# A change to a kernel

A Trainium2 kernel in raw Bass. Each change is traced through the code before it is run; then its result is given, and at the end why.

## The inputs

From the reference program:

~~~python
kernel_name = 'mk_flamingo_gated_d2_seqx_r8_4b49d9'
~~~

The reference program's inputs, by name, type and shape:

~~~text
x: float32 [8, 128, 128]
ctx_1024: float32 [8, 128, 128]
g_xattn: float32 [2]
g_ffn: float32 [2]
L0_xattn_wq: float32 [128, 128]
L0_xattn_bq: float32 [128]
L0_xattn_wk: float32 [128, 128]
L0_xattn_bk: float32 [128]
L0_xattn_wv: float32 [128, 128]
L0_xattn_bv: float32 [128]
L0_xattn_wo: float32 [128, 128]
L0_xattn_bo: float32 [128]
L0_ffn_Wg: float32 [16, 128]
L0_ffn_W1: float32 [16, 128, 128]
L0_ffn_b1: float32 [16, 128]
L0_ffn_W2: float32 [16, 128, 128]
L0_ffn_b2: float32 [16, 128]
L0_ffn_W3: float32 [16, 128, 128]
L0_ffn_b3: float32 [16, 128]
L1_xattn_Wq: float32 [128, 128]
L1_xattn_bq: float32 [128]
L1_xattn_Wk: float32 [128, 128]
L1_xattn_bk: float32 [128]
L1_xattn_Wv: float32 [128, 128]
L1_xattn_bv: float32 [128]
L1_ffn_weight: float32 [128, 128]
L1_ffn_aux_weight1: float32 [128, 128]
L1_ffn_aux_weight2: float32 [128, 128]
L1_ffn_bias: float32 [128]
~~~

## The kernel

This version passes the check below. Parts that the changes do not touch are left out, as marked.

~~~python
import numpy as np
import concourse.bass as bass
from concourse import mybir
from contextlib import ExitStack
F32 = mybir.dt.float32
F32R = mybir.dt.float32r
BF16 = mybir.dt.bfloat16
F16 = mybir.dt.float16
U32 = mybir.dt.uint32
ALU = mybir.AluOpType
ACT = mybir.ActivationFunctionType
AX = mybir.AxisListType.X
P = 128
D = 128
B = 8
HALVES = 2
HB = B // HALVES
HT = HB * P
T = B * P
H = 16
HD = D // H
E = 16
G = 4
EG = E // G
EPS = 1e-5
ROUTE_SCALE = 2.5
BIG = 3.0e38
TAKEN = 3.3e38
A_WK, A_WQ, A_ID, A_COL = 0, D, 2 * D, 3 * D
A_W = 3 * D + 4
(W_V, W_O, W_Q1, W_K1, W_F, W_A1, W_A2, W_G, W_LOW) = (0, 256, 384, 512, 640, 768, 896, 1024, 1024 + E)
B_W = W_LOW + G * G
Q_PARTS = (0, 0, 0, 1, 1, 2)
K_PARTS = (0, 1, 2, 0, 1, 0)
MAX_ROW = HD * len(Q_PARTS)
TWO_ONES = 0x3F803F80
GROUPS = 4
GH = H // GROUPS
NG = B * GROUPS
ST_LAG = 9
AV_LAG = ST_LAG + 3
VC = 3 * HD + 1
RING = 4
SETS = (range(0, HB), range(HB, HB + 2), range(HB + 2, B))
STEPS = NG + AV_LAG + GROUPS
EARLY = 2
CHUNKS = ((0, 2), (2, 5), (5, 10), (10, 16))
STEP_EXP = 42
STEP_N2 = 32
HRING = 4
WEB = 4
AHEAD = 2
def flamingo(nc, x, ctx_t, w_a, w_b, rows, gates, b2, w_big, b_cols, out):
    scale0 = float(HD) ** -0.5
    scale1 = float(D) ** -0.5
    web_dram = nc.dram_tensor("web_dram", [E, T], F32, kind="Internal").ap()
    stack = ExitStack()
    with stack:
        def sb(name, shape, dt=F32):
            return stack.enter_context(nc.sbuf_tensor(name, shape, dt))
        def sem(name):
            return stack.enter_context(nc.semaphore(name))
        def set_seqs(k):
            return slice(SETS[k].start, SETS[k].stop)
        def set_tok(k):
            return slice(SETS[k].start * P, SETS[k].stop * P)
        def set_cols(k):
            return slice(0, len(SETS[k]) * P)
        def norm_range(norm, k):
            return seqs_range(k) if norm == 2 else SETS[k]
        def flat(ap):
            return ap.rearrange("p b t -> p (b t)")
        x0 = sb("x0", [P, B, D])
# ... lines 74 to 80 left out
        ctx_sb = sb("ctx_sb", [P, T])
        wa = sb("wa", [P, A_W])
        wb = sb("wb", [P, B_W])
        row_sb = sb("row_sb", [P, 4 * D])
        gate_sb = sb("gate_sb", [P, 4])
        tg = sb("tg", [P, 4])
# ... lines 87 to 93 left out
        var_eps = sb("var_eps", [P, B])
        rstd = sb("rstd", [P, B])
        minus_half = sb("minus_half", [P, B])
        identb = sb("identb", [P, P], BF16)
# ... lines 98 to 102 left out
        k1_t = sb("k1_t", [P, T])
# ... lines 104 to 110 left out
        wf = sb("wf", [P, 2, D])
# ... lines 112 to 123 left out
        with ExitStack() as first:
            def once(name, shape, dt=F32):
                return first.enter_context(nc.sbuf_tensor(name, shape, dt))
# ... lines 127 to 143 left out
        den1 = sb("den1", [P, 2, B])
        ps = stack.enter_context(nc.psum_tensor("ps", [P, 8, 512], F32))
        ident = wa[:, A_ID:A_ID + P]
        x_in, ctx_in, wa_in, wb_in, row_in, gate_in, b2_in, bcol_in = (
            sem(n) for n in ("x_in", "ctx_in", "wa_in", "wb_in", "row_in", "gate_in", "b2_in", "bcol_in"))
        rows_in = [sem(f"rows_in{n}") for n in range(4)]
        negm_in = [sem(f"negm_in{n}") for n in range(2)]
        web_in = [sem(f"web_in{n}") for n in range(WEB)]
# ... lines 152 to 154 left out
        vec = sem("vec")
        vec_u = sem("vec_u")
        pads, pools_ready = sem("pads"), sem("pools_ready")
        var_ready, rstd_ready, xn_ready, xn_tr, xn_t_ready = (
            sem(n) for n in ("var_ready", "rstd_ready", "xn_ready", "xn_tr", "xn_t_ready"))
        proj_ready, part1, rest_ready, part2, part3 = (
            sem(n) for n in ("proj_ready", "part1", "rest_ready", "part2", "part3"))
        v_proj, v_evac, v_part1, v_rest, v_part2, v_done = (
            sem(n) for n in ("v_proj", "v_evac", "v_part1", "v_rest", "v_part2", "v_done"))
        k1_proj, k1_evac, wf_mm, wf_evac, tg_ready, identb_ready, xb_ready, bcol_ready = (
            sem(n) for n in ("k1_proj", "k1_evac", "wf_mm", "wf_evac", "tg_ready", "identb_ready", "xb_ready",
                             "bcol_ready"))
# ... lines 167 to 181 left out
        def wait(eng, s, count):
            if not isinstance(count, int) or count > 0:
                eng.wait_ge(s, count)
        def tok(b):
            return slice(b * P, (b + 1) * P)
        def half(h):
            return slice(h * HT, (h + 1) * HT)
        def seqs(h):
            return slice(h * HB, (h + 1) * HB)
        def seqs_range(h):
            return range(h * HB, (h + 1) * HB)
        def w_of(e):
            if isinstance(e, int) and e < EARLY:
                return w_first[:, e:e + 1, :]
            return w_rest[:, bass.ds(e - EARLY, 1), :]
        def by_vec(j):
            return j % GROUPS == GROUPS - 1
        def wait_p2(eng, j):
            if j >= 0:
                if by_vec(j):
                    eng.wait_ge(p2_vec, j // GROUPS + 1)
                else:
                    eng.wait_ge(p2_pool, j - j // GROUPS + 1)
        def t_before_negm(b):
            return b + max(0, b - 3)
        def t_before_o(b):
            return min(B, b + 4) + b
        NORMS = [(2, 0), (2, 1), (3, 0), (4, 0), (3, 1), (3, 2), (4, 1), (4, 2)]
        def norm_count(norm, h):
            return NORMS.index((norm, h)) + 1
        def stage_bank(stage, k):
            n = ("experts", "norm 3", "queries", "scores", "probabilities", "values", "norm 4", "last").index(stage)
            return (6, 0, 2)[k] + n % 2
        def norm_bank(norm, h):
            return (0, 6)[h] if norm == 2 else stage_bank(f"norm {norm}", h)
        def gate_bank(h):
            return (1, 7)[h]
        def wts_bank(h):
            return (0, 6)[h]
        block = stack.enter_context(nc.Block())
        @block.sync
        def _(sp):
            sp.dma_start(x0[:, :, :], x.rearrange("b t d -> t b d")).then_inc(x_in, 16)
            sp.dma_start(ctx_sb[:, :], ctx_t).then_inc(ctx_in, 16)
            sp.dma_start(wa[:, :], w_a).then_inc(wa_in, 16)
            sp.dma_start(wb[:, :], w_b).then_inc(wb_in, 16)
            sp.dma_start(row_sb[:, :], rows.partition_broadcast(P)).then_inc(row_in, 16)
            sp.dma_start(gate_sb[:, :], gates.partition_broadcast(P)).then_inc(gate_in, 16)
            for n in range(4):
                dst, terms = (qs, Q_PARTS) if n % 2 else (ks, K_PARTS)
                sp.wait_ge(pads, n + 1)
                for part, ready in enumerate((part1, part2, part3)):
                    sp.wait_ge(ready, n + 1)
                    for r, term in enumerate(terms):
                        if term == part:
                            sp.dma_start(dst[r * HD:(r + 1) * HD, :, half(n // 2)],
                                         parts[n][:, part, :]).then_inc(rows_in[n], 16)
            sp.dma_start(b2_sb[:, :], b2).then_inc(b2_in, 16)
            sp.dma_start(bcol[:, :, 1:3], b_cols).then_inc(bcol_in, 16)
            def bring_weights(c):
                lo, hi = CHUNKS[c]
                dst = w_first if c == 0 else w_rest[:, lo - EARLY:hi - EARLY, :]
                sp.dma_start(dst, w_big[:, lo:hi, :]).then_inc(raw_in[c], 16)
            sp.wait_ge(v_proj, 4)
            sp.wait_ge(k1_proj, 2)
            bring_weights(0)
            for b in range(B):
                sp.wait_ge(t_evac, t_before_negm(b) + 1)
                sp.dma_start(qs[MAX_ROW:MAX_ROW + 2, :, tok(b)], negm_rows[:, b % 2, :]).then_inc(negm_in[b % 2], 16)
            def store_weights(h):
                sp.wait_ge(wt_evac, h + 1)
                sp.dma_start(web_dram[:, half(h)], wt_t[:, half(h)]).then_inc(wt_out, 16)
                sp.wait_ge(wt_out, 16 * (h + 1))
            def spread(u, e, s, h):
                wait(sp, mult_done, u - (WEB - 1))
                sp.dma_start(web[:, s, :], web_dram[bass.ds(e, 1), half(h)].partition_broadcast(P))\
                    .then_inc(web_in[s], 16)
            sp.wait_ge(st_ready, NG)
            bring_weights(1)
            store_weights(0)
            for s in range(WEB):
                spread(s, s, s, 0)
            bring_weights(2)
            bring_weights(3)
            with sp.Fori(WEB, E - WEB + 1, WEB) as e:
                for s in range(WEB):
                    spread(e + s, e + s, s, 0)
            store_weights(1)
            with sp.Fori(0, E - WEB + 1, WEB) as e:
                for s in range(WEB):
                    spread(e + (E + s), e + s, s, 1)
            out_t = out.rearrange("b t d -> t b d")
            for k in range(len(SETS)):
                sp.wait_ge(x4_done, k + 1)
                sp.dma_start(out_t[:, set_seqs(k), :], x4[:, set_seqs(k), :]).then_inc(out_done, 16)
            sp.wait_ge(out_done, 16 * len(SETS))
        @block.gpsimd
        def _(pool):
            pool.memset(minus_half[:, :], -0.5).then_inc(pools_ready, 1)
            pool.memset(ks[:, :, 0:HT].bitcast(U32), TWO_ONES).then_inc(pads, 1)
            pool.memset(qs[:, :, 0:HT].bitcast(U32), 0).then_inc(pads, 1)
            pool.wait_ge(pools_ready, 1)
            pool.wait_ge(var_ready, 1)
            pool.tensor_tensor(rstd[:, :], var_eps[:, :], minus_half[:, :], ALU.pow).then_inc(rstd_ready, 1)
            pool.memset(ks[:, :, HT:T].bitcast(U32), TWO_ONES).then_inc(pads, 1)
            pool.memset(qs[:, :, HT:T].bitcast(U32), 0).then_inc(pads, 1)
            pool.memset(v_parts[:, :, VC - 1:VC], 1.0).then_inc(pools_ready, 1)
            for h in range(HALVES):
                hv = slice(h * HB * H, (h + 1) * HB * H)
                vf = flat(xn[:, seqs(h), :]).rearrange("p (n d) -> p n d", d=HD)
                pool.wait_ge(v_part1, h + 1)
                pool.tensor_tensor(vf, vf, v_parts[:, hv, 2 * HD:3 * HD], ALU.subtract).then_inc(v_rest, 1)
                pool.wait_ge(v_part2, h + 1)
                pool.tensor_tensor(v_parts[:, hv, 0:HD], vf, v_parts[:, hv, HD:2 * HD], ALU.subtract).then_inc(v_done, 1)
            def root(norm, k):
                bs = norm_range(norm, k)
                pool.wait_ge(var_ready, 1 + norm_count(norm, k))
                pool.tensor_tensor(rstd[:, bs.start:bs.stop], var_eps[:, bs.start:bs.stop],
                                   minus_half[:, bs.start:bs.stop], ALU.pow).then_inc(rstd_ready, 1)
            def split13(e):
                pool.wait_ge(w_hi, e + 1)
                pool.tensor_tensor(wl[:, bass.ds(e, 1), 0:2 * D], w_of(e)[:, :, 0:2 * D],
                                   wh[:, bass.ds(e, 1), 0:2 * D].bitcast(F32), ALU.subtract).then_inc(w13_lo, 1)
            for j in range(NG):
                if j == STEP_N2 - ST_LAG:
                    root(2, 0)
                if j in (NG - 6, NG - 2):
                    split13(0 if j == NG - 6 else 1)
                if not by_vec(j):
                    pool.wait_ge(exp_done, j + 1)
                    wait(pool, av_done, j - RING + 1)
                    pool.tensor_tensor(p2[:, j % RING, :], pe[:, j % RING, :], p1[:, j % RING, :],
                                       ALU.subtract).then_inc(p2_pool, 1)
            def weight(u, s, w):
                pool.wait_ge(web_in[w], (u - w) * (16 // WEB) + 16)
                pool.wait_ge(h0_done, u + 1)
                if not isinstance(u, int) or u >= HRING:
                    pool.wait_ge(lo_done[s], u - HRING + 2 - s)
                pool.tensor_tensor(hw[:, w, :], h0[:, s, :], web[:, w, :], ALU.mult).then_inc(mult_done, 1)
            def low_h(u, w):
                pool.wait_ge(hi_done, u + 1)
                pool.tensor_tensor(hl[:, w, :], hw[:, w, :], hh[:, w, :].bitcast(F32),
                                   ALU.subtract).then_inc(lo_done[1], 2)
            for u in range(2 * E):
                if EARLY <= u + AHEAD < E:
                    split13(u + AHEAD)
                if u >= 4 and u % 2 == 0:
                    low_h(u - 3, (u - 3) % HRING)
                weight(u, u % 2, u % WEB)
                if u == 1:
                    root(2, 1)
                if u == E + 5:
                    root(3, 0)
            for norm, k in NORMS[3:]:
                root(norm, k)
        @block.scalar
        def _(act):
            act.wait_ge(gate_in, 16)
            act.activation(tg[:, :], gate_sb[:, :], ACT.Tanh).then_inc(tg_ready, 1)
            act.wait_ge(wa_in, 16)
            act.activation(identb[:, :], ident, ACT.Copy).then_inc(identb_ready, 1)
            def first_part(n):
                col = A_COL + (1 - n % 2)
                act.wait_ge(proj_ready, n + 1)
                act.activation(parts[n][:, 0, :], ps[:, n, :], ACT.Identity, bias=wa[:, col:col + 1]).then_inc(part1, 1)
            def second_part(n):
                act.wait_ge(rest_ready, n + 1)
                act.activation(parts[n][:, 1, :], rest[:, n % 2, :], ACT.Copy).then_inc(part2, 1)
            for h in range(HALVES):
                first_part(2 * h)
                act.wait_ge(xn_tr, h + 1)
                act.activation(xn_t[:, half(h)], ps[:, 4 + h, :], ACT.Copy).then_inc(xn_t_ready, 1)
                second_part(2 * h)
                first_part(2 * h + 1)
                second_part(2 * h + 1)
            act.wait_ge(pools_ready, 2)
            for h in range(HALVES):
                hv = slice(h * HB * H, (h + 1) * HB * H)
                vf = flat(xn[:, seqs(h), :]).rearrange("p (n d) -> p n d", d=HD)
                act.wait_ge(v_evac, 2 * h + 2)
                act.activation(v_parts[:, hv, 2 * HD:3 * HD], vf, ACT.Copy).then_inc(v_part1, 1)
                act.wait_ge(v_rest, h + 1)
                act.activation(v_parts[:, hv, HD:2 * HD], vf, ACT.Copy).then_inc(v_part2, 1)
            for h in range(HALVES):
                act.wait_ge(k1_proj, h + 1)
                act.activation(k1_t[:, half(h)], ps[:, 4 + h, :], ACT.Identity,
                               bias=wa[:, A_COL + 3:A_COL + 4]).then_inc(k1_evac, 1)
            for n in range(2):
                act.wait_ge(wf_mm, n + 1)
                act.activation(wf[:, n, :], ps[:, 7, 0:D], ACT.Copy).then_inc(wf_evac, 1)
            act.wait_ge(bcol_in, 16)
            act.activation(bcol[:, :, 0:1], bcol[:, :, 1:2], ACT.Copy, scale=0.5).then_inc(bcol_ready, 1)
            act.wait_ge(b2_in, 16)
            act.activation(b2_twice[:, :], b2_sb[:, :], ACT.Copy, scale=2.0).then_inc(b2_ready, 1)
            def norm_out(norm, k):
                bs = norm_range(norm, k)
                columns, src = slice(bs.start * P, bs.stop * P), ps[:, norm_bank(norm, k), 0:len(bs) * P]
                act.wait_ge(xn_tr, HALVES + norm_count(norm, k))
                if norm == 2:
                    act.activation(xh[:, columns], src, ACT.Copy)
                act.activation(xn_t[:, columns], src, ACT.Copy).then_inc(xn_t_ready, 1)
            def gate_exponential(h):
                act.wait_ge(gate_evac, h + 1)
                act.activation(sg[:, seqs(h), :], raw[:, seqs(h), :], ACT.Exp, scale=-1.0).then_inc(gate_exp, 1)
            def high_w(e):
                if isinstance(e, int):
                    act.wait_ge(raw_in[[e < hi for lo, hi in CHUNKS].index(True)], 16)
                act.activation(wh[:, bass.ds(e, 1), :], w_of(e), ACT.Copy).then_inc(w_hi, 1)
            def high_h(u):
                w = u % HRING
                act.wait_ge(mult_done, u + 1)
                wait(act, w2_done, u - (HRING - 1))
                act.activation(hh[:, w, :], hw[:, w, :], ACT.Copy).then_inc(hi_done, 1)
            def first_product(u, e, s):
                act.wait_ge(a_ready, u + 1)
                wait(act, h0_done, u - 1)
                act.activation(a1[:, s, :], ps[:, s, :], ACT.Identity,
                               bias=bcol[:, bass.ds(e, 1), 1:2].rearrange("p e o -> p (e o)"))
                act.activation(th[:, s, :], ps[:, s, :], ACT.Tanh, scale=0.5,
                               bias=bcol[:, bass.ds(e, 1), 0:1].rearrange("p e o -> p (e o)")).then_inc(act_t, 1)
            act.wait_ge(rows_in[2], 16 * len(K_PARTS))
            act.wait_ge(rows_in[3], 16 * len(Q_PARTS))
            for step in range(STEPS):
                if step == STEP_N2 + 2:
                    norm_out(2, 0)
                if step == STEP_N2 + 4:
                    gate_exponential(0)
                if step in (STEP_EXP - 6, STEP_EXP - 4):
                    high_w(0 if step == STEP_EXP - 6 else 1)
                j = step - ST_LAG
                if 0 <= j < NG:
                    act.wait_ge(st_ready, j + 1)
                    wait_p2(act, j - RING)
                    act.activation(pe[:, j % RING, :], ps[:, 2 + j % 2, :], ACT.Exp, scale=scale0)
                    wait(act, av_done, j - RING + 1)
                    act.activation(p1[:, j % RING, :], ps[:, 2 + j % 2, :], ACT.Exp, scale=scale0).then_inc(exp_done, 1)
                if step % GROUPS == 1:
                    b = step // GROUPS - 1
                    if 0 <= b < B:
# ... lines 421 to 423 left out
                        act.activation(negm_rows[:, b % 2, :], ps[0:2 * H, 6, 0:P // 2].bitcast(BF16),
                                       ACT.Copy).then_inc(t_evac, 1)
                    b = step // GROUPS - 4
                    if 0 <= b < B:
# ... lines 428 to 434 left out
            def y_out(k):
                h, first = divmod(SETS[k].start, HB)
                act.wait_ge(w2_done, E * (h + 1))
                act.activation(y_t[:, set_tok(k)], ps[:, 4 + h, first * P:(first + len(SETS[k])) * P],
                               ACT.Copy).then_inc(y_evac, 1)
            def queries(k):
                act.wait_ge(q1_mm, k + 1)
                act.activation(q1_t[:, set_tok(k)], ps[:, stage_bank("queries", k), set_cols(k)], ACT.Identity,
                               bias=wa[:, A_COL + 2:A_COL + 3]).then_inc(q1_evac, 1)
            def exponentials(k):
                act.wait_ge(negm1_done, k + 1)
                for i, b in enumerate(SETS[k]):
                    e = act.activation(pr[:, b, :], ps[:, stage_bank("scores", k), tok(i)], ACT.Exp, scale=scale1,
                                       bias=negm1[:, 1, b:b + 1], accum_out=den1[:, 0, b:b + 1])
                e.then_inc(p_done, 1)
            def last_tanh(k):
                act.wait_ge(f_add, k + 1)
                act.activation(fft[:, set_seqs(k), :], ff[:, set_seqs(k), :], ACT.Tanh).then_inc(f_tanh, 1)
# ... lines 453 to 487 left out
        @block.tensor
        def _(pe_):
            def norm_turn(norm, k):
                pe_.wait_ge(xn_ready, HALVES + norm_count(norm, k))
                turn_sequences(norm_range(norm, k), norm_bank(norm, k))
            def gate_scores(h):
                pe_.wait_ge(xn_t_ready, HALVES + norm_count(2, h))
                for i in range(HB):
                    m = pe_.matmul(ps[:, gate_bank(h), i * E:(i + 1) * E], xn_t[:, tok(h * HB + i)],
                                   wb[:, W_G:W_G + E], start=True, stop=True)
                m.then_inc(gate_mm, 1)
            def turn_weights(h):
                pe_.wait_ge(wts_ready, h + 1)
                pe_.wait_ge(low_done, h + 1)
                for i in range(HB):
                    t = pe_.transpose(ps[0:E, wts_bank(h), tok(i)], wts[:, h * HB + i, :], ident)
                t.then_inc(wts_tr, 1)
            def turn_sequences(bs, bank):
                for i, b in enumerate(bs):
                    t = pe_.transpose(ps[:, bank, tok(i)], xn[:, b, :], ident)
                t.then_inc(xn_tr, 1)
            pe_.wait_ge(ctx_in, 16)
            pe_.wait_ge(wa_in, 16)
            for h in range(HALVES):
                pe_.matmul(ps[:, 2 * h, :], wa[:, A_WK:A_WK + D], ctx_sb[:, half(h)], start=True,
                           stop=True).then_inc(proj_ready, 1)
                pe_.wait_ge(xn_ready, h + 1)
                turn_sequences(seqs_range(h), 4 + h)
                pe_.wait_ge(xn_t_ready, h + 1)
                pe_.matmul(ps[:, 2 * h + 1, :], wa[:, A_WQ:A_WQ + D], xn_t[:, half(h)], start=True,
                           stop=True).then_inc(proj_ready, 1)
            pe_.wait_ge(wb_in, 16)
            for n in range(4):
                wait(pe_, v_evac, n - 1)
# ... lines 522 to 529 left out
            pe_.matmul(ps[:, 7, 0:D], wb[:, W_A1:W_A1 + D], wb[:, W_A2:W_A2 + D], start=True,
                       stop=True).then_inc(wf_mm, 1)
            pe_.wait_ge(wf_evac, 1)
            pe_.matmul(ps[:, 7, 0:D], wb[:, W_F:W_F + D], wf[:, 0, :], start=True, stop=True).then_inc(wf_mm, 1)
            def up(u):
                h, e = divmod(u, E)
                wait(pe_, w13_lo, min(u, E - 1) + 1)
                for bank, col, freed, ready in ((u % 2, 0, act_t, a_ready), (2 + u % 2, D, h0_done, c_ready)):
                    wait(pe_, freed, u - 1)
                    cols = slice(col, col + D)
                    pe_.matmul(ps[:, bank, :], wh[:, e, cols], xh[:, half(h)], start=True, stop=False)
                    pe_.matmul(ps[:, bank, :], wh[:, e, cols], xl[:, half(h)], start=False, stop=False)
                    pe_.matmul(ps[:, bank, :], wl[:, e, cols], xh[:, half(h)], start=False,
                               stop=True).then_inc(ready, 1)
            pe_.wait_ge(identb_ready, 1)
            pe_.wait_ge(rest_ready, 4)
            pe_.wait_ge(wf_evac, 2)
            pe_.wait_ge(k1_evac, 2)
            for step in range(STEPS):
                if step == STEP_N2 + 2:
                    pe_.wait_ge(max_done, NG)
# ... lines 551 to 556 left out
                if j < NG:
                    b, g = divmod(j, GROUPS)
                    if j % (GROUPS * HB) == 0:
                        for n in (0, 1):
                            pe_.wait_ge(rows_in[2 * (b // HB) + n], 16 * len(Q_PARTS))
                    wait(pe_, max_done, j - 1)
                    for i in range(GH):
                        m = pe_.matmul(ps[:, j % 2, tok(i)], qs[:, g * GH + i, tok(b)], ks[:, g * GH + i, tok(b)],
                                       start=True, stop=True)
                    m.then_inc(s_ready, 1)
                j = step - ST_LAG
                if 0 <= j < NG:
                    b, g = divmod(j, GROUPS)
                    if g == 0:
                        pe_.wait_ge(negm_in[b % 2], 16 * (b // 2 + 1))
# ... lines 572 to 576 left out
                j = step - AV_LAG
                if 0 <= j < NG:
                    b, g = divmod(j, GROUPS)
                    if j % (GROUPS * HB) == 0:
                        pe_.wait_ge(v_done, b // HB + 1)
                    if g == 0:
                        wait(pe_, o_done, b - 1)
# ... lines 584 to 591 left out
                if step % GROUPS == 1:
                    b = step // GROUPS - 1
                    if 0 <= b < B:
                        pe_.wait_ge(negm_ready, b + 1)
                        wait(pe_, t_evac, t_before_negm(b))
                        pe_.transpose(ps[0:2 * H, 6, 0:P // 2].bitcast(BF16), negm_parts[:, b % 2, :],
                                      identb[:, :]).then_inc(t_ready, 1)
                    b = step // GROUPS - 4
                    if 0 <= b < B:
                        pe_.wait_ge(o_done, b + 1)
                        wait(pe_, t_evac, t_before_o(b))
                        pe_.transpose(ps[:, 6, 0:P], o_nat[:, b % 2, :], ident).then_inc(t_ready, 1)
                if step % GROUPS == 2:
                    b = step // GROUPS - 4
                    if 0 <= b < B:
                        pe_.wait_ge(t_evac, t_before_o(b) + 1)
                        wait(pe_, x1_done, b)
                        pe_.matmul(ps[:, 7, 0:D], o_t[:, b % 2, :], wb[:, W_O:W_O + D], start=True,
                                   stop=True).then_inc(o_proj, 1)
                if step in (STEP_EXP, STEP_EXP + 2):
# ... lines 612 to 616 left out
            def down(u):
                h, e = divmod(u, E)
                pe_.wait_ge(lo_done[u % 2], u + 2 - u % 2)
                wait(pe_, w2_lo, min(u, E - 1) + 1)
                y = ps[:, 4 + h, :]
                cols = slice(2 * D, 3 * D)
                pe_.matmul(y, wh[:, e, cols], hh[:, u % HRING, :], start=False, stop=False, skip_group_check=True)
                pe_.matmul(y, wh[:, e, cols], hl[:, u % HRING, :], start=False, stop=False, skip_group_check=True)
                pe_.matmul(y, wl[:, e, cols], hh[:, u % HRING, :], start=False, stop=True,
                           skip_group_check=True).then_inc(w2_done, 1)
            def open_sum(h):
                pe_.wait_ge(wt_evac, h + 1)
                pe_.matmul(ps[:, 4 + h, :], b2_twice[:, :], wt_t[:, half(h)], start=True, stop=True).then_inc(b2_mm, 1)
            def y_back(k):
                pe_.wait_ge(y_evac, k + 1)
                for i, b in enumerate(SETS[k]):
                    t = pe_.transpose(ps[:, stage_bank("experts", k), tok(i)], y_t[:, tok(b)], ident)
                t.then_inc(y_tr, 1)
            def queries(k):
                pe_.wait_ge(xn_t_ready, HALVES + norm_count(3, k))
                pe_.matmul(ps[:, stage_bank("queries", k), set_cols(k)], wb[:, W_Q1:W_Q1 + D], xn_t[:, set_tok(k)],
                           start=True, stop=True).then_inc(q1_mm, 1)
            def scores(k):
                pe_.wait_ge(q1_evac, k + 1)
                for i, b in enumerate(SETS[k]):
                    m = pe_.matmul(ps[:, stage_bank("scores", k), tok(i)], q1_t[:, tok(b)], k1_t[:, tok(b)],
                                   start=True, stop=True)
                m.then_inc(s1_mm, 1)
            def turn_probabilities(k):
                pe_.wait_ge(p_done, k + 1)
                for i, b in enumerate(SETS[k]):
                    t = pe_.transpose(ps[:, stage_bank("probabilities", k), tok(i)], pr[:, b, :], ident)
                t.then_inc(p_tr, 1)
            def by_values(k):
                pe_.wait_ge(p_evac, k + 1)
                for i, b in enumerate(SETS[k]):
                    m = pe_.matmul(ps[:, stage_bank("values", k), tok(i)], pr_t[:, b, :], v1[:, b, :],
                                   start=True, stop=True)
                m.then_inc(av1_mm, 1)
            def last_product(k):
                pe_.wait_ge(xn_t_ready, HALVES + norm_count(4, k))
                for i, b in enumerate(SETS[k]):
                    m = pe_.matmul(ps[:, stage_bank("last", k), tok(i)], xn_t[:, tok(b)], wf[:, 1, :],
                                   start=True, stop=True)
                m.then_inc(f_mm, 1)
# ... lines 662 to 712 left out
        def _(dve):
            chain = [0]
            def link(ins):
                chain[0] += 1
                ins.then_inc(vec, 1)
                dve.wait_ge(vec, chain[0])
            def statistics(src, bs):
                for b in bs:
                    s = dve.bn_stats(stats[:, b, :], src[:, b, :])
                link(s)
                for b in bs:
                    s = dve.bn_aggr(mv[:, b, :], stats[:, b, :])
                link(s)
                dve.tensor_scalar(var_eps[:, bs.start:bs.stop], mv[:, bs.start:bs.stop, 1:2]
                                  .rearrange("p b o -> p (b o)"), EPS, None, ALU.add).then_inc(var_ready, 1)
            def scaled(src, bs):
                for b in bs:
                    s = dve.tensor_scalar(xn[:, b, :], src[:, b, :], mv[:, b, 0:1], rstd[:, b:b + 1], ALU.subtract,
                                          ALU.mult)
                return s
            def normalise(norm, k, src):
                dve.wait_ge(rstd_ready, 1 + norm_count(norm, k))
                scaled(src, norm_range(norm, k)).then_inc(xn_ready, 1)
            def norm_low(h):
                dve.wait_ge(xn_t_ready, HALVES + norm_count(2, h))
                dve.tensor_tensor(xl[:, half(h)], ps[:, norm_bank(2, h), :], xh[:, half(h)].bitcast(F32),
                                  ALU.subtract).then_inc(low_done, 1)
            def gate_out(h):
                dve.wait_ge(gate_mm, h + 1)
                dve.tensor_copy(raw[:, seqs(h), :], ps[:, gate_bank(h), 0:HB * E].rearrange("p (b e) -> p b e", b=HB))\
                    .then_inc(gate_evac, 1)
            def compare_groups(h):
                r, g = raw[:, seqs(h), :], gmax[:, seqs(h), :]
                dve.memset(cand[:, seqs(h), 0:4], BIG)
                dve.wait_ge(gate_evac, h + 1)
                link(dve.tensor_reduce(g.rearrange("p b g -> p (b g)"), r.rearrange("p b (g e) -> p (b g) e", g=G), AX,
                                       ALU.max))
                mine = g.unsqueeze(3).broadcast_to([P, HB, G, G])
                other = g.unsqueeze(2).broadcast_to([P, HB, G, G])
                dve.tensor_tensor(cmp_a[:, seqs(h)], other, mine, ALU.is_gt)
                link(dve.tensor_tensor(cmp_b[:, seqs(h)], other, mine, ALU.is_ge))
            def rank_groups(h):
                above, level, place = cmp_a[:, seqs(h)], cmp_b[:, seqs(h)], rank[:, seqs(h), :]
                before = wb[:, W_LOW:W_LOW + G * G].rearrange("p (g o) -> p g o", g=G).unsqueeze(1)\
                    .broadcast_to([P, HB, G, G])
                link(dve.tensor_tensor(level, level, before, ALU.mult))
                link(dve.tensor_tensor(above, above, level, ALU.max))
                link(dve.tensor_reduce(place, above, AX, ALU.add))
            def candidates(h):
                r, place = raw[:, seqs(h), :], rank[:, seqs(h), :]
                link(dve.tensor_scalar(place, place, 2.0, -BIG, ALU.is_ge, ALU.mult))
                link(dve.tensor_tensor(cand[:, seqs(h), 4:4 + E].rearrange("p b (g e) -> p b g e", g=G),
                                       r.rearrange("p b (g e) -> p b g e", g=G),
                                       place.unsqueeze(3).broadcast_to([P, HB, G, EG]), ALU.add))
                for b in seqs_range(h):
                    m = dve.max(top8[:, b, :], cand[:, b, :])
                link(m)
            def mark_chosen(h):
                for b in seqs_range(h):
                    m = dve.match_replace(left[:, b, :], top8[:, b, :], cand[:, b, :], TAKEN)
                link(m)
            def sigmoids(h):
                sig = sg[:, seqs(h)]
                dve.wait_ge(gate_exp, h + 1)
                link(dve.tensor_scalar(sig, sig, 1.0, None, ALU.add))
                link(dve.reciprocal(sig, sig))
            def share(h):
                sig, chosen, w, total = (t[:, seqs(h)] for t in (sg, left, wts, wsum))
                link(dve.scalar_tensor_tensor(w, chosen[:, :, 4:4 + E], (BIG + TAKEN) / 2, sig, ALU.is_ge, ALU.mult))
                link(dve.tensor_reduce(total, w, AX, ALU.add))
                link(dve.reciprocal(total, total))
                link(dve.tensor_scalar(total, total, ROUTE_SCALE / 2, None, ALU.mult))
                dve.tensor_tensor(w, w, total.unsqueeze(2).broadcast_to([P, HB, E]), ALU.mult).then_inc(wts_ready, 1)
            def weights_out(h):
                dve.wait_ge(wts_tr, h + 1)
                dve.tensor_copy(wt_t[:, half(h)], ps[0:E, wts_bank(h), :]).then_inc(wt_evac, 1)
            def low_h(u):
                w = u % HRING
                dve.wait_ge(hi_done, u + 1)
                dve.tensor_tensor(hl[:, w, :], hw[:, w, :], hh[:, w, :].bitcast(F32),
                                  ALU.subtract).then_inc(lo_done[u % 2], 2)
            def product(u):
                e, s = u % E, u % 2
                dve.wait_ge(act_t, u + 1)
                dve.scalar_tensor_tensor(uu[:, s, :], th[:, s, :], 1.0, a1[:, s, :], ALU.add,
                                         ALU.mult).then_inc(vec_u, 1)
                if u < E:
                    split2(e)
                dve.wait_ge(c_ready, u + 1)
                wait(dve, mult_done, u - 1)
                dve.wait_ge(vec_u, u + 1)
                dve.scalar_tensor_tensor(h0[:, s, :], ps[:, 2 + s, :], bcol[:, e, 2:3], uu[:, s, :], ALU.add,
                                         ALU.mult).then_inc(h0_done, 1)
            def split2(e):
                dve.wait_ge(w_hi, e + 1)
                dve.tensor_tensor(wl[:, bass.ds(e, 1), 2 * D:3 * D], w_of(e)[:, :, 2 * D:3 * D],
                                  wh[:, bass.ds(e, 1), 2 * D:3 * D].bitcast(F32), ALU.subtract).then_inc(w2_lo, 1)
            dve.wait_ge(x_in, 16)
            statistics(x0, range(B))
            dve.wait_ge(rstd_ready, 1)
            for h in range(HALVES):
                scaled(x0, seqs_range(h)).then_inc(xn_ready, 1)
            for n in range(4):
                col = A_COL + (1 - n % 2)
                dve.wait_ge(part1, n + 1)
                wait(dve, part2, n - 1)
                r = rest[:, n % 2, :]
                dve.scalar_tensor_tensor(r, ps[:, n, :], wa[:, col:col + 1], parts[n][:, 0, :], ALU.add,
                                         ALU.subtract).then_inc(rest_ready, 1)
                dve.wait_ge(part2, n + 1)
                dve.tensor_tensor(parts[n][:, 2, :], r, parts[n][:, 1, :], ALU.subtract).then_inc(part3, 1)
            dve.wait_ge(row_in, 16)
            dve.wait_ge(xn_tr, HALVES)
            for n in range(4):
                dve.wait_ge(v_proj, n + 1)
# ... lines 828 to 901 left out
            def after_experts(k):
                dve.wait_ge(y_tr, k + 1)
                link(dve.scalar_tensor_tensor(flat(x2[:, set_seqs(k), :]), ps[:, stage_bank("experts", k), set_cols(k)],
                                              tg[:, 2:3], flat(x1[:, set_seqs(k), :]), ALU.mult, ALU.add))
                statistics(x2, SETS[k])
            def maxima(k):
                dve.wait_ge(s1_mm, k + 1)
                link(dve.tensor_reduce(negm1[:, 0, set_seqs(k)],
                                       ps[:, stage_bank("scores", k), set_cols(k)].rearrange("p (b k) -> p b k", k=P),
                                       AX, ALU.max, negate=True))
                dve.tensor_scalar(negm1[:, 1, set_seqs(k)], negm1[:, 0, set_seqs(k)], scale1, None,
                                  ALU.mult).then_inc(negm1_done, 1)
            def probabilities_out(k):
                dve.wait_ge(p_tr, k + 1)
                dve.tensor_copy(flat(pr_t[:, set_seqs(k), :]),
                                ps[:, stage_bank("probabilities", k), set_cols(k)]).then_inc(p_evac, 1)
                link(dve.reciprocal(den1[:, 1, set_seqs(k)], den1[:, 0, set_seqs(k)]))
                link(dve.tensor_scalar(den1[:, 1, set_seqs(k)], den1[:, 1, set_seqs(k)], tg[:, 1:2], None, ALU.mult))
            def after_attention(k):
                dve.wait_ge(av1_mm, k + 1)
                for i, b in enumerate(SETS[k]):
                    m = dve.scalar_tensor_tensor(x3[:, b, :], ps[:, stage_bank("values", k), tok(i)],
                                                 den1[:, 1, b:b + 1], x2[:, b, :], ALU.mult, ALU.add)
                link(m)
                statistics(x3, SETS[k])
            def last_bias(k):
                dve.wait_ge(f_mm, k + 1)
                dve.tensor_tensor(ff[:, set_seqs(k), :],
                                  ps[:, stage_bank("last", k), set_cols(k)].rearrange("p (b d) -> p b d", d=D),
                                  row_sb[:, 3 * D:4 * D].unsqueeze(1).broadcast_to([P, len(SETS[k]), D]),
                                  ALU.add).then_inc(f_add, 1)
            def result(k):
                dve.wait_ge(f_tanh, k + 1)
                dve.scalar_tensor_tensor(x4[:, set_seqs(k), :], fft[:, set_seqs(k), :], tg[:, 3:4],
                                         x3[:, set_seqs(k), :], ALU.mult, ALU.add).then_inc(x4_done, 1)
# ... lines 937 to 992 left out
def kernel(**inputs):
# ... lines 994 to 996 left out
    def by_depth(a):
        return a.reshape(H, HD, -1).transpose(1, 0, 2).reshape(D, -1)
# ... lines 999 to 1018 left out
    for name in arrays:
        arrays[name] = np.ascontiguousarray(arrays[name])
        args.append(nc.dram_tensor(name, arrays[name].shape, F32, kind="ExternalInput").ap())
    args.append(nc.dram_tensor("out", (B, P, D), F32, kind="ExternalOutput").ap())
# ... lines 1023 to 1026 left out
~~~

## The check

Each version is built for the chip and then run in the instruction-level simulator with its race detector on. The run must end, and the outputs must be finite and agree with the reference within bounds. A version can fail by a data race, a semaphore race, a deadlock, NaN or inf, wrong values, a read of memory that it has not written, or a refusal by the build. The simulator fills memory that was never written with NaN and refuses most reads of bytes that still belong to an earlier tile.

## Change 1, to the kernel above

~~~diff
--- before.py
+++ after.py
@@ -67,7 +67,7 @@
         def set_cols(k):
             return slice(0, len(SETS[k]) * P)
         def norm_range(norm, k):
-            return seqs_range(k) if norm == 2 else SETS[k]
+            return seqs_range(k) if norm <= 2 else SETS[k]
         def flat(ap):
             return ap.rearrange("p b t -> p (b t)")
         x0 = sb("x0", [P, B, D])
@@ -144,8 +144,9 @@
         den1 = sb("den1", [P, 2, B])
         ps = stack.enter_context(nc.psum_tensor("ps", [P, 8, 512], F32))
         ident = wa[:, A_ID:A_ID + P]
-        x_in, ctx_in, wa_in, wb_in, row_in, gate_in, b2_in, bcol_in = (
-            sem(n) for n in ("x_in", "ctx_in", "wa_in", "wb_in", "row_in", "gate_in", "b2_in", "bcol_in"))
+        x_in, ctx_in = ([sem(f"{n}_in{h}") for h in range(HALVES)] for n in ("x", "ctx"))
+        wa_in, wb_in, row_in, gate_in, b2_in, bcol_in = (
+            sem(n) for n in ("wa_in", "wb_in", "row_in", "gate_in", "b2_in", "bcol_in"))
         rows_in = [sem(f"rows_in{n}") for n in range(4)]
         negm_in = [sem(f"negm_in{n}") for n in range(2)]
         web_in = [sem(f"web_in{n}") for n in range(WEB)]
@@ -206,14 +207,14 @@
             return b + max(0, b - 3)
         def t_before_o(b):
             return min(B, b + 4) + b
-        NORMS = [(2, 0), (2, 1), (3, 0), (4, 0), (3, 1), (3, 2), (4, 1), (4, 2)]
+        NORMS = [(1, 0), (1, 1), (2, 0), (2, 1), (3, 0), (4, 0), (3, 1), (3, 2), (4, 1), (4, 2)]
         def norm_count(norm, h):
             return NORMS.index((norm, h)) + 1
         def stage_bank(stage, k):
             n = ("experts", "norm 3", "queries", "scores", "probabilities", "values", "norm 4", "last").index(stage)
             return (6, 0, 2)[k] + n % 2
         def norm_bank(norm, h):
-            return (0, 6)[h] if norm == 2 else stage_bank(f"norm {norm}", h)
+            return 4 + h if norm == 1 else (0, 6)[h] if norm == 2 else stage_bank(f"norm {norm}", h)
         def gate_bank(h):
             return (1, 7)[h]
         def wts_bank(h):
@@ -221,9 +222,12 @@
         block = stack.enter_context(nc.Block())
         @block.sync
         def _(sp):
-            sp.dma_start(x0[:, :, :], x.rearrange("b t d -> t b d")).then_inc(x_in, 16)
-            sp.dma_start(ctx_sb[:, :], ctx_t).then_inc(ctx_in, 16)
+            x_t = x.rearrange("b t d -> t b d")
+            sp.dma_start(x0[:, seqs(0), :], x_t[:, seqs(0), :]).then_inc(x_in[0], 16)
             sp.dma_start(wa[:, :], w_a).then_inc(wa_in, 16)
+            sp.dma_start(x0[:, seqs(1), :], x_t[:, seqs(1), :]).then_inc(x_in[1], 16)
+            for h in range(HALVES):
+                sp.dma_start(ctx_sb[:, half(h)], ctx_t[:, half(h)]).then_inc(ctx_in[h], 16)
             sp.dma_start(wb[:, :], w_b).then_inc(wb_in, 16)
             sp.dma_start(row_sb[:, :], rows.partition_broadcast(P)).then_inc(row_in, 16)
             sp.dma_start(gate_sb[:, :], gates.partition_broadcast(P)).then_inc(gate_in, 16)
@@ -277,12 +281,17 @@
             sp.wait_ge(out_done, 16 * len(SETS))
         @block.gpsimd
         def _(pool):
+            def root(norm, k):
+                bs = norm_range(norm, k)
+                pool.wait_ge(var_ready, norm_count(norm, k))
+                pool.tensor_tensor(rstd[:, bs.start:bs.stop], var_eps[:, bs.start:bs.stop],
+                                   minus_half[:, bs.start:bs.stop], ALU.pow).then_inc(rstd_ready, 1)
             pool.memset(minus_half[:, :], -0.5).then_inc(pools_ready, 1)
             pool.memset(ks[:, :, 0:HT].bitcast(U32), TWO_ONES).then_inc(pads, 1)
+            pool.wait_ge(pools_ready, 1)
+            for h in range(HALVES):
+                root(1, h)
             pool.memset(qs[:, :, 0:HT].bitcast(U32), 0).then_inc(pads, 1)
-            pool.wait_ge(pools_ready, 1)
-            pool.wait_ge(var_ready, 1)
-            pool.tensor_tensor(rstd[:, :], var_eps[:, :], minus_half[:, :], ALU.pow).then_inc(rstd_ready, 1)
             pool.memset(ks[:, :, HT:T].bitcast(U32), TWO_ONES).then_inc(pads, 1)
             pool.memset(qs[:, :, HT:T].bitcast(U32), 0).then_inc(pads, 1)
             pool.memset(v_parts[:, :, VC - 1:VC], 1.0).then_inc(pools_ready, 1)
@@ -293,11 +302,6 @@
                 pool.tensor_tensor(vf, vf, v_parts[:, hv, 2 * HD:3 * HD], ALU.subtract).then_inc(v_rest, 1)
                 pool.wait_ge(v_part2, h + 1)
                 pool.tensor_tensor(v_parts[:, hv, 0:HD], vf, v_parts[:, hv, HD:2 * HD], ALU.subtract).then_inc(v_done, 1)
-            def root(norm, k):
-                bs = norm_range(norm, k)
-                pool.wait_ge(var_ready, 1 + norm_count(norm, k))
-                pool.tensor_tensor(rstd[:, bs.start:bs.stop], var_eps[:, bs.start:bs.stop],
-                                   minus_half[:, bs.start:bs.stop], ALU.pow).then_inc(rstd_ready, 1)
             def split13(e):
                 pool.wait_ge(w_hi, e + 1)
                 pool.tensor_tensor(wl[:, bass.ds(e, 1), 0:2 * D], w_of(e)[:, :, 0:2 * D],
@@ -336,10 +340,7 @@
                 root(norm, k)
         @block.scalar
         def _(act):
-            act.wait_ge(gate_in, 16)
-            act.activation(tg[:, :], gate_sb[:, :], ACT.Tanh).then_inc(tg_ready, 1)
             act.wait_ge(wa_in, 16)
-            act.activation(identb[:, :], ident, ACT.Copy).then_inc(identb_ready, 1)
             def first_part(n):
                 col = A_COL + (1 - n % 2)
                 act.wait_ge(proj_ready, n + 1)
@@ -354,6 +355,16 @@
                 second_part(2 * h)
                 first_part(2 * h + 1)
                 second_part(2 * h + 1)
+            act.activation(identb[:, :], ident, ACT.Copy).then_inc(identb_ready, 1)
+            act.wait_ge(gate_in, 16)
+            act.activation(tg[:, :], gate_sb[:, :], ACT.Tanh).then_inc(tg_ready, 1)
+            for h in range(HALVES):
+                act.wait_ge(k1_proj, h + 1)
+                act.activation(k1_t[:, half(h)], ps[:, 4 + h, :], ACT.Identity,
+                               bias=wa[:, A_COL + 3:A_COL + 4]).then_inc(k1_evac, 1)
+            for n in range(2):
+                act.wait_ge(wf_mm, n + 1)
+                act.activation(wf[:, n, :], ps[:, 7, 0:D], ACT.Copy).then_inc(wf_evac, 1)
             act.wait_ge(pools_ready, 2)
             for h in range(HALVES):
                 hv = slice(h * HB * H, (h + 1) * HB * H)
@@ -362,13 +373,6 @@
                 act.activation(v_parts[:, hv, 2 * HD:3 * HD], vf, ACT.Copy).then_inc(v_part1, 1)
                 act.wait_ge(v_rest, h + 1)
                 act.activation(v_parts[:, hv, HD:2 * HD], vf, ACT.Copy).then_inc(v_part2, 1)
-            for h in range(HALVES):
-                act.wait_ge(k1_proj, h + 1)
-                act.activation(k1_t[:, half(h)], ps[:, 4 + h, :], ACT.Identity,
-                               bias=wa[:, A_COL + 3:A_COL + 4]).then_inc(k1_evac, 1)
-            for n in range(2):
-                act.wait_ge(wf_mm, n + 1)
-                act.activation(wf[:, n, :], ps[:, 7, 0:D], ACT.Copy).then_inc(wf_evac, 1)
             act.wait_ge(bcol_in, 16)
             act.activation(bcol[:, :, 0:1], bcol[:, :, 1:2], ACT.Copy, scale=0.5).then_inc(bcol_ready, 1)
             act.wait_ge(b2_in, 16)
@@ -376,7 +380,7 @@
             def norm_out(norm, k):
                 bs = norm_range(norm, k)
                 columns, src = slice(bs.start * P, bs.stop * P), ps[:, norm_bank(norm, k), 0:len(bs) * P]
-                act.wait_ge(xn_tr, HALVES + norm_count(norm, k))
+                act.wait_ge(xn_tr, norm_count(norm, k))
                 if norm == 2:
                     act.activation(xh[:, columns], src, ACT.Copy)
                 act.activation(xn_t[:, columns], src, ACT.Copy).then_inc(xn_t_ready, 1)
@@ -399,8 +403,6 @@
                                bias=bcol[:, bass.ds(e, 1), 1:2].rearrange("p e o -> p (e o)"))
                 act.activation(th[:, s, :], ps[:, s, :], ACT.Tanh, scale=0.5,
                                bias=bcol[:, bass.ds(e, 1), 0:1].rearrange("p e o -> p (e o)")).then_inc(act_t, 1)
-            act.wait_ge(rows_in[2], 16 * len(K_PARTS))
-            act.wait_ge(rows_in[3], 16 * len(Q_PARTS))
             for step in range(STEPS):
                 if step == STEP_N2 + 2:
                     norm_out(2, 0)
@@ -409,6 +411,9 @@
                 if step in (STEP_EXP - 6, STEP_EXP - 4):
                     high_w(0 if step == STEP_EXP - 6 else 1)
                 j = step - ST_LAG
+                if j == 0:
+                    act.wait_ge(rows_in[2], 16 * len(K_PARTS))
+                    act.wait_ge(rows_in[3], 16 * len(Q_PARTS))
                 if 0 <= j < NG:
                     act.wait_ge(st_ready, j + 1)
                     wait_p2(act, j - RING)
@@ -488,10 +493,10 @@
         @block.tensor
         def _(pe_):
             def norm_turn(norm, k):
-                pe_.wait_ge(xn_ready, HALVES + norm_count(norm, k))
+                pe_.wait_ge(xn_ready, norm_count(norm, k))
                 turn_sequences(norm_range(norm, k), norm_bank(norm, k))
             def gate_scores(h):
-                pe_.wait_ge(xn_t_ready, HALVES + norm_count(2, h))
+                pe_.wait_ge(xn_t_ready, norm_count(2, h))
                 for i in range(HB):
                     m = pe_.matmul(ps[:, gate_bank(h), i * E:(i + 1) * E], xn_t[:, tok(h * HB + i)],
                                    wb[:, W_G:W_G + E], start=True, stop=True)
@@ -506,9 +511,9 @@
                 for i, b in enumerate(bs):
                     t = pe_.transpose(ps[:, bank, tok(i)], xn[:, b, :], ident)
                 t.then_inc(xn_tr, 1)
-            pe_.wait_ge(ctx_in, 16)
             pe_.wait_ge(wa_in, 16)
             for h in range(HALVES):
+                pe_.wait_ge(ctx_in[h], 16)
                 pe_.matmul(ps[:, 2 * h, :], wa[:, A_WK:A_WK + D], ctx_sb[:, half(h)], start=True,
                            stop=True).then_inc(proj_ready, 1)
                 pe_.wait_ge(xn_ready, h + 1)
@@ -541,10 +546,6 @@
                     pe_.matmul(ps[:, bank, :], wh[:, e, cols], xl[:, half(h)], start=False, stop=False)
                     pe_.matmul(ps[:, bank, :], wl[:, e, cols], xh[:, half(h)], start=False,
                                stop=True).then_inc(ready, 1)
-            pe_.wait_ge(identb_ready, 1)
-            pe_.wait_ge(rest_ready, 4)
-            pe_.wait_ge(wf_evac, 2)
-            pe_.wait_ge(k1_evac, 2)
             for step in range(STEPS):
                 if step == STEP_N2 + 2:
                     pe_.wait_ge(max_done, NG)
@@ -559,12 +560,16 @@
                     if j % (GROUPS * HB) == 0:
                         for n in (0, 1):
                             pe_.wait_ge(rows_in[2 * (b // HB) + n], 16 * len(Q_PARTS))
+                    if j == 0:
+                        pe_.wait_ge(rest_ready, 2)
                     wait(pe_, max_done, j - 1)
                     for i in range(GH):
                         m = pe_.matmul(ps[:, j % 2, tok(i)], qs[:, g * GH + i, tok(b)], ks[:, g * GH + i, tok(b)],
                                        start=True, stop=True)
                     m.then_inc(s_ready, 1)
                 j = step - ST_LAG
+                if j == 0:
+                    pe_.wait_ge(rest_ready, 4)
                 if 0 <= j < NG:
                     b, g = divmod(j, GROUPS)
                     if g == 0:
@@ -577,6 +582,8 @@
                 j = step - AV_LAG
                 if 0 <= j < NG:
                     b, g = divmod(j, GROUPS)
+                    if j == 0:
+                        pe_.wait_ge(k1_evac, 2)
                     if j % (GROUPS * HB) == 0:
                         pe_.wait_ge(v_done, b // HB + 1)
                     if g == 0:
@@ -592,6 +599,8 @@
                 if step % GROUPS == 1:
                     b = step // GROUPS - 1
                     if 0 <= b < B:
+                        if b == 0:
+                            pe_.wait_ge(identb_ready, 1)
                         pe_.wait_ge(negm_ready, b + 1)
                         wait(pe_, t_evac, t_before_negm(b))
                         pe_.transpose(ps[0:2 * H, 6, 0:P // 2].bitcast(BF16), negm_parts[:, b % 2, :],
@@ -605,6 +614,8 @@
                     b = step // GROUPS - 4
                     if 0 <= b < B:
                         pe_.wait_ge(t_evac, t_before_o(b) + 1)
+                        if b == 0:
+                            pe_.wait_ge(wf_evac, 2)
                         wait(pe_, x1_done, b)
                         pe_.matmul(ps[:, 7, 0:D], o_t[:, b % 2, :], wb[:, W_O:W_O + D], start=True,
                                    stop=True).then_inc(o_proj, 1)
@@ -633,7 +644,7 @@
                     t = pe_.transpose(ps[:, stage_bank("experts", k), tok(i)], y_t[:, tok(b)], ident)
                 t.then_inc(y_tr, 1)
             def queries(k):
-                pe_.wait_ge(xn_t_ready, HALVES + norm_count(3, k))
+                pe_.wait_ge(xn_t_ready, norm_count(3, k))
                 pe_.matmul(ps[:, stage_bank("queries", k), set_cols(k)], wb[:, W_Q1:W_Q1 + D], xn_t[:, set_tok(k)],
                            start=True, stop=True).then_inc(q1_mm, 1)
             def scores(k):
@@ -654,7 +665,7 @@
                                    start=True, stop=True)
                 m.then_inc(av1_mm, 1)
             def last_product(k):
-                pe_.wait_ge(xn_t_ready, HALVES + norm_count(4, k))
+                pe_.wait_ge(xn_t_ready, norm_count(4, k))
                 for i, b in enumerate(SETS[k]):
                     m = pe_.matmul(ps[:, stage_bank("last", k), tok(i)], xn_t[:, tok(b)], wf[:, 1, :],
                                    start=True, stop=True)
@@ -731,10 +742,10 @@
                                           ALU.mult)
                 return s
             def normalise(norm, k, src):
-                dve.wait_ge(rstd_ready, 1 + norm_count(norm, k))
+                dve.wait_ge(rstd_ready, norm_count(norm, k))
                 scaled(src, norm_range(norm, k)).then_inc(xn_ready, 1)
             def norm_low(h):
-                dve.wait_ge(xn_t_ready, HALVES + norm_count(2, h))
+                dve.wait_ge(xn_t_ready, norm_count(2, h))
                 dve.tensor_tensor(xl[:, half(h)], ps[:, norm_bank(2, h), :], xh[:, half(h)].bitcast(F32),
                                   ALU.subtract).then_inc(low_done, 1)
             def gate_out(h):
@@ -807,11 +818,11 @@
                 dve.wait_ge(w_hi, e + 1)
                 dve.tensor_tensor(wl[:, bass.ds(e, 1), 2 * D:3 * D], w_of(e)[:, :, 2 * D:3 * D],
                                   wh[:, bass.ds(e, 1), 2 * D:3 * D].bitcast(F32), ALU.subtract).then_inc(w2_lo, 1)
-            dve.wait_ge(x_in, 16)
-            statistics(x0, range(B))
-            dve.wait_ge(rstd_ready, 1)
             for h in range(HALVES):
-                scaled(x0, seqs_range(h)).then_inc(xn_ready, 1)
+                dve.wait_ge(x_in[h], 16)
+                statistics(x0, seqs_range(h))
+            for h in range(HALVES):
+                normalise(1, h, x0)
             for n in range(4):
                 col = A_COL + (1 - n % 2)
                 dve.wait_ge(part1, n + 1)
~~~

### Trace

1. The hunks, in order.
 - `norm_range` now gives halves for norm 1 also.
 - `x_in` and `ctx_in` become lists with one semaphore per half.
 - `NORMS` gains `(1, 0), (1, 1)` in front; `norm_bank` gives banks 4 and 5 for norm 1.
 - sync: x0 and ctx_sb load by halves, wa between them.
 - gpsimd: `root` moves up, its wait loses `1 +`; two `root(1, h)` replace the whole-width pow; one qs memset moves after them.
 - scalar: tg and identb move after the q/k parts; k1 and wf evacuation move before the v parts; `norm_out` loses `HALVES +`; the rows_in[2], [3] waits move to j == 0.
 - tensor: counts lose `HALVES +`; ctx waits per half; the waits on identb, rest, wf and k1 move into the step loop.
 - vector: counts lose their offsets; statistics of x0 by halves, then `normalise(1, h, x0)`.

2. Loads. Are all bytes of x0 and ctx_sb written before being read? The vector queue waits `x_in[h]` at 16 before `statistics(x0, seqs_range(h))`, and the tensor queue waits `ctx_in[h]` before the matmul of `half(h)`. Each semaphore has one DMA, so 16 means all data landed, as the Trainium skill's DMA page states. Later vector readers of x0 follow both waits in their queue. Closed.

3. Counts of the shifted names. Indices are now (1,0)=1, (1,1)=2, (2,0)=3, (2,1)=4, (3,0)=5, (4,0)=6, (3,1)=7, (3,2)=8, (4,1)=9, (4,2)=10. Formerly xn_ready for (2,0) was 2+1=3; now 3. var_ready had one increment for norm 1 and now has two, so (2,0) is 3 as needed. xn_tr and xn_t_ready for (3,0) were 2+3=5; now 5. These agree.

4. Norm 1. Vector increments var_ready to 1 after var_eps[0:4] and to 2 after var_eps[4:8]. Pool waits `pools_ready` 1 for minus_half, then 1 and 2 on var_ready, writing rstd[0:4] and rstd[4:8]. `normalise(1, h, x0)` waits rstd_ready 1 and 2. The mv reads come after `link`. Pads still rise in the order ks, qs, ks, qs, which is what `sp.wait_ge(pads, n + 1)` expects. Closed.

5. Scalar order. Can k1 before the v parts form a cycle? k1_proj comes from the tensor queue after v_proj, which needs `v_evac` from vector; vector's printed waits up to there are row_in, xn_tr and v_proj, plus part1 and part2, which scalar issued earlier. No visible wait leads back to v_part1, though lines 522-529 and 828-901 are left out. tg needs only gate_in. No cycle shows.

6. Bank waits on tensor. Scores at j = 0 write banks 0 and 1; `rest_ready` 2 means vector read banks 0 and 1, and each `rest` waits part1, so scalar's reads are done too. Banks 2 and 3 at step 9 wait rest_ready 4. Attention at step 12 waits k1_evac 2, covering banks 4 and 5. Bank 7 at step 18 waits wf_evac 2; identb is awaited at step 5, before its transpose. Bank 6's earlier use lies in left-out lines, and negm_ready comes from the vector queue. The scalar rows_in waits at step 9 precede the first write of pe and p1; which memory the left-out buffers share is not printed.

7. Other readers of `NORMS`. Does anything index it by position? Yes, an untouched line on gpsimd: `for norm, k in NORMS[3:]:` followed by `root(norm, k)`. Before, the tail was (4,0), (3,1), (3,2), (4,1), (4,2), because (2,0), (2,1), (3,0) were done inside loops. Now the tail is (2,1), (3,0), (4,0), (3,1), (3,2), (4,1), (4,2). The diff has no hunk on that line; the hunk at 336 starts below it.

8. Run pool by hand. Norm 1 gives rstd_ready 1 and 2. `root(2, 0)` at j = 23 gives 3, `root(2, 1)` at u = 1 gives 4, `root(3, 0)` at u = 21 gives 5. After u = 31 the tail runs `root(2, 1)` again: var_ready 4 is long met, rstd[4:8] is rewritten, rstd_ready becomes 6. Then `root(3, 0)` again: var_ready 5 is met, it reads var_eps[0:4], writes rstd[0:4], and makes 7. Only then does the real `root(4, 0)` wait var_ready 6, write rstd[0:4] and make 8.

9. The consumer. `normalise(4, 0, x3)` waits `rstd_ready` 6, the value made by the repeated root(2, 1). Vector then runs `scaled`, reading rstd[:, 0:1] to [:, 3:4]. Pool's repeated `root(3, 0)` and the real `root(4, 0)` write exactly those columns with no wait on xn_ready or anything else from that normalise. Does some wait order them? Their only waits are var_ready 5 and 6, and vector raises var_ready to 6 before normalise(4, 0). So vector's reads and pool's two writes are unordered, on every schedule. rstd and var_eps are Vector/GpSimd SBUF; the Trainium skill's overview says the engines are ordered only by semaphores.

10. The same shift repeats. (3,1) expects 7, which the repeated root(3, 0) gives, while its true root makes 9; (3,2), (4,1) and (4,2) are likewise two early. Pool's repeated root(3, 0) also reads var_eps[0:4], possibly against `statistics(x3, SETS[0])`; whether the last h0_done orders that depends on left-out queue order. Does this hang instead? Extra increments only let vector run sooner, and every var_ready it owes is still raised, so no wait starves.

11. Is it a semaphore race? All rstd_ready increments come from pool in one order, so the counting itself is determinate; the damage is the unordered rstd access. Stale values might also give wrong numbers: rstd[0:4] could hold norm 3's factors when norm 4 reads it. With the detector on, the conflict on the same bytes is expected to be reported ahead of the output comparison.

12. Weighing. The early hunks hold in the printed lines. The stale slice `NORMS[3:]` adds two roots and releases the norm (4,0) scaling two increments early, certain on any schedule. The forecast is a data race on rstd between gpsimd and vector; wrong values would be the next consequence.

Verdict before the run: it fails with a data race (chance of passing: 3 in 100).

### Result

The version failed with a data race.

~~~text
RaceCondition: Single-core race (core 0)
WRITE(var_eps) without proper synchronization with prior op READ(var_eps) which is Pool instruction #108, but this WRITE is only synchronized with Pool instructions through #106.
Prior Instruction I-521 :  PL TensorTensor wait:S[var_ready]>=5 out=[dt.float32@rstd_set:[[8, 128], [1, 4]]] in=[dt.float32@var_eps_set:[[8, 128], [1, 4]], dt.float32@minus_half_set:[[8, 128], [1, 4]]] op=AluOpType.pow  update:S[rstd_ready]++1
Current Instruction I-3083 : DVE TensorScalarPtr wait:S[vec]>=63 out=[dt.float32@var_eps_set:[[8, 128], [1, 4]]] in=[dt.float32@mv_set+1:[[16, 128], [2, 4]], 0.00001] op0=AluOpType.add reverse0=False op1=AluOpType.bypass reverse1=False apply_transpose=False is_tensor_scalar_addr=False is_scalar_tensor_tensor=False is_tensor_tensor_scan=False negate_second_output=False  update:S[var_ready]++1
~~~

## Trying a fix

Steps 7 and 8 found this fault: the reader in the message, I-521, waiting for `var_ready` 5, is the repeated `root(3, 0)` from `NORMS[3:]`; the write of `var_eps` is vector's later statistics. Step 10 doubted this pair. The slice must start at (4, 0), index 5.

~~~diff
--- before.py
+++ after.py
@@ -337,5 +337,5 @@
                 if u == E + 5:
                     root(3, 0)
-            for norm, k in NORMS[3:]:
+            for norm, k in NORMS[5:]:
                 root(norm, k)
         @block.scalar
~~~

With the slice at 5, pool runs each of the ten roots once, in the order of `NORMS`, so `rstd_ready` reaches 6 only after the true `root(4, 0)`, and each read of `var_eps` precedes the increment that releases the vector queue to overwrite it. No other positional use of `NORMS` is printed. The remaining risk is a second fault hidden behind this one: the moved tensor and scalar waits, whose neighbours in left-out lines cannot be checked. Chance of passing: 88 in 100.

The patched version passed the check.

The pass confirms that starting the slice at 5 removes the reported race, which is a cure adding no order and giving up no part of the change; the patched version was not run on a chip. No run tested the other hunks alone. "No other positional use of `NORMS` is printed" is false: `norm_count` returns `NORMS.index((norm, h)) + 1`, which follows the shift. Naming the reader and writer rests partly on left-out vector calls.

## Why change 1 failed

Before the change, `NORMS[3:]` was protected by its position: it began at `(4, 0)`, the first norm whose root no loop had done. Two entries in front moved that place to 5, and the slice did not follow.

The deciding rule is the one in the Trainium skill's overview: the engines are ordered only through semaphores. The repeated `root(3, 0)` raises `rstd_ready` to 7, and no wait of vector's before the reported write of `var_eps` covers it: the message gives that write as synchronized only through pool instruction #106, and the read is #108. A chip can be harmed (not run): vector could scale x3 with norm 3's rstd.

The trace in hindsight. Step 7 decided it, with the counts of step 8. Step 11 expected the rstd conflict ("the damage is the unordered rstd access"); the pair reported was on var_eps, which step 10 had raised as a possibility. The report settles its doubt: the last h0_done did not order the pair. The rstd fault of step 9 stands in the code but was not the one reported; the patched version has neither. Small slips: step 6, "Scores at j = 0 write banks 0 and 1", while `ps[:, j % 2, tok(i)]` gives bank 0 at j = 0 and bank 1 at j = 1; step 5's list of vector's printed waits omits `x_in[h]`, `rstd_ready` and the `vec` waits. Steps 5 and 6 rested partly on left-out lines.

To carry over. When entries are added to or taken from a list whose positions serve as semaphore counts, so that later entries shift, check every slice or index of that list in untouched lines, and count which increments each wait then meets.
